# A change to a kernel

A Trainium2 kernel in raw Bass. Each change is traced through the code before it is run; then its result is given, and at the end why.

## The inputs

The reference program's inputs, by name, type and shape:

~~~text
L0_attn_x: float32 [8, 256, 256]
L0_attn_w_qkv: float32 [768, 256]
L0_attn_w_lr: float32 [6, 256]
L0_attn_w_o: float32 [256, 256]
L0_attn_w0: float32 [2, 128, 128]
L0_attn_w1: float32 [2, 128, 128]
L0_attn_w2: float32 [2, 128, 128]
L0_attn_o_norm_w: float32 [128]
L0_ffn_gate_w: float32 [16, 256]
L0_ffn_w13: float32 [16, 352, 256]
L0_ffn_w2: float32 [16, 256, 176]
L0_ffn_sw13: float32 [704, 256]
L0_ffn_sw2: float32 [256, 352]
L0_c: float32 [8, 256]
L0_wmod: float32 [256, 1536]
~~~

## The kernel

This version passes the check below. Parts that the changes do not touch are left out, as marked.

~~~python
import math
import struct
from contextlib import ExitStack
import concourse.bass as bass
from concourse import mybir
F32 = mybir.dt.float32
F32R = mybir.dt.float32r
BF16 = mybir.dt.bfloat16
ALU = mybir.AluOpType
ACT = mybir.ActivationFunctionType
AX = mybir.AxisListType
P = 128
B, L, D = 8, 256, 256
T = B * L
NT = T // P
TPB = L // P
BLK = 512
NBLK = T // BLK
KC = D // P
NH, HD = 2, 128
QKV = 3 * D
NLR = 3 * NH
NMAT = B * NH * 3
MPG = BLK // P
NGRP = NMAT // MPG
E, I, TOPK = 16, 176, 6
IS = 2 * I
ROWS = E * I + IS
CH = -(-ROWS // P)
CPG = 5
NWG = CH // CPG
SPLITS = 3
CROWS = E + 1
WCOLS = KC * 2 * P + D
LN_EPS = 1e-5
L2_EPS = 1e-5
BASE_LR = 0.01
BASE_LR_INV = BASE_LR + math.log(-math.expm1(-BASE_LR))
NS_COEFFS = [(4.0848, -6.8946, 2.927), (3.9505, -6.3029, 2.6377), (3.7418, -5.5913, 2.3037),
# ... lines 40 to 45 stand in the diff
    return struct.unpack("<f", struct.pack("<I", bits))[0]
NS = [tuple(as_bf16(v) for v in abc) for abc in NS_COEFFS]
def build(nc, x_d, c_d, wmod_d, qkvw_d, w02_d, w1_d, wnat_d, wo_d, onw_d, gate_d, sel_d, ident_d, moew_d, out_d):
    ctx = ExitStack()
    with ctx:
# ... lines 51 to 53 left out
        def region(nbytes):
            at = top[0]
# ... lines 56 to 58 left out
        def at(name, shape, dt, offset):
            return nc.alloc_sbuf_tensor_at(name, shape, dt, offset=offset)
        def sb(name, shape, dt):
            n = 1
            for s in shape[1:]:
                n *= s
            return at(name, shape, dt, region(n * (2 if dt == BF16 else 4)))
        K16 = T * 2 * 4
        R_x = region(K16)
        R_q = region(K16)
        R_k = region(K16)
        R_v = region(K16)
        R_qT = region(K16)
# ... lines 72 to 77 stand in the diff
        x = at("x", [P, NT, D], F32, R_x)
        qk = at("qk", [P, 2 * NH, NT, P], F32, R_q)
        v = at("v", [P, NH, NT, P], F32, R_v)
        qT = at("qT", [P, NH, T], F32, R_qT)
        kT = at("kT", [P, NH, T], F32, R_kT)
        vT = at("vT", [P, NH, T], F32, R_vT)
        h1T = at("h1T", [P, KC, T], F32, R_dw)
# ... lines 85 to 94 stand in the diff
        wlo = [at("wlo0", [P, CPG, WCOLS], F32R, R_v), at("wlo1", [P, CPG, WCOLS], F32R, R_x)]
        def carve(start, names):
            made, where = [], start
            for name, shape, dt in names:
                n = 2 if dt == BF16 else 4
                for s in shape[1:]:
                    n *= s
                made.append(at(name, shape, dt, where))
                where += (n + 31) // 32 * 32
            return made, where
        (wmod, xn, sq, ohot, garow, gaab, gasg), end = carve(R_tmp, [
            ("wmod", [P, KC, 6 * D], F32), ("xn", [P, 4, D], F32), ("sq", [P, 2, BLK], F32), ("ohot", [B, B, P], F32),
            ("garow", [B, D], F32), ("gaab", [B, D], F32), ("gasg", [B, D], F32)])
        assert end <= R_wo
        (qkvw,), end = carve(R_qT, [("qkvw", [P, KC, QKV + NLR], F32)])
        assert end <= R_kT
        (woT, wnat), end = carve(end, [("woT", [P, NH, D], F32), ("wnat", [P, 6, P], F32)])
        assert end <= R_kT
        names = [(f"{n}{i}", [P, 4, P], F32) for i in range(2) for n in ("s_", "hid", "dhb", "dgb", "kl0", "kl2", "vl1")]
        tb, end = carve(R_tmp, names + [("sg", [P, 4, P], F32), ("u", [P, 4, P], F32)])
# ... lines 115 to 133 stand in the diff
        identb = sb("identb", [P, P], BF16)
        aI = sb("aI", [P, NS_STEPS, P], BF16)
        ones = sb("ones", [P, P], F32)
        w02 = sb("w02", [P, NH, 2 * P], F32)
        w1s = sb("w1s", [P, NH, P], F32)
        gatew = sb("gatew", [P, KC, E], F32)
        sel = sb("sel", [SPLITS * CROWS, CH, P], BF16)
        c3T = sb("c3T", [SPLITS * CROWS, T], BF16)
        cT = sb("cT", [P, KC, B], F32)
        scT = sb("scT", [P, KC, B], F32)
        modc = sb("modc", [P, 6, KC, B], F32)
# ... lines 145 to 147 left out
        eps = sb("eps", [P, 1], F32)
        zero = sb("zero", [P, 1], F32)
        wss = sb("wss", [P, 6], F32)
# ... lines 151 to 156 stand in the diff
        lra = sb("lra", [P, NT, NLR], F32)
        lrs = sb("lrs", [P, NT, NLR], F32)
        lrq = sb("lrq", [P, NT, NLR], F32)
        lrp = sb("lrp", [P, NT, NLR], F32)
        lr = sb("lr", [P, NT, NLR], F32)
        fss = sb("fss", [P, NMAT], F32)
# ... lines 163 to 169 stand in the diff
        mx = sb("mx", [P, NT], F32)
        sm = sb("sm", [P, NT], F32)
        junk = sb("junk", [P, P], F32)
        banks = [ctx.enter_context(nc.psum_tensor(f"ps{i}", [P, 2 * BLK], F32)) for i in range(4)]
        def bank(i):
            return banks[i // 2][:, (i % 2) * BLK:(i % 2 + 1) * BLK]
        S = {n: sem(n) for n in (
            "ld_x0", "ld_x1", "ld_mod", "ld_qkv", "ld_c", "ld_wn", "ld_w", "ld_sel", "ld_raw0", "ld_raw1", "st_out",
            "const", "silu_c", "mod_ps", "mod_sb", "mod_ok", "ohot_ok", "ga_ps", "ga_sb", "ga_ok", "gb_ps", "gb_done", "wn_ss",
            "stat1", "stat", "sd", "rs_ok", "xn_ok", "tr_ps", "h1_ok",
            "qkv_ps", "qk_sb", "v_sb", "sq_ok", "ss_ok", "nrm", "nrm_ok", "sc_k", "sc_q", "at_ps", "at_sb_a", "at_sb_v",
            "lr_z", "lr_e", "lr_c", "lr_ok",
# ... lines 182 to 190 stand in the diff
        def bc(ap, n):
            return ap.to_broadcast(list(ap.shape[:-1]) + [n])
# ... lines 193 to 202 left out
        def c3_ps(blk):
            return bank(4 + blk % 2).bitcast(BF16)[0:SPLITS * CROWS, 0:BLK]
# ... lines 205 to 223 left out
        def _(po):
# ... lines 225 to 228 left out
            for t in range(NT):
                q_t = qk[:, 0:NH, t, :]
                po.tensor_tensor(q_t, q_t, bc(rn[:, 0:NH, t:t + 1], P), ALU.mult).then_inc(S["sc_q"], 1)
            po.wait_ge(S["lr_ok"], 1)
            po.wait_ge(S["sc_k"], NT)
            for b in range(B):
                i, t = b % 2, b * TPB
                if b >= 2:
                    po.wait_ge(S["dw_ps"], b - 1)
                for h in range(NH):
                    for dst, j in ((kl0, 0), (kl2, 2)):
                        out = dst[i][:, :, :].rearrange("p (t h) d -> p t h d", h=NH)[:, :, h, :]
                        po.tensor_tensor(out, qk[:, NH + h, t:t + TPB, :], bc(lr[:, t:t + TPB, 3 * h + j:3 * h + j + 1], P),
# ... lines 242 to 248 stand in the diff
                        po.wait_ge(S["x_init"], NGRP)
# ... lines 250 to 256 stand in the diff
                po.tensor_copy(whi[wg % 2][:, c, :], raw[:, j % 2, :]).then_inc(S["w_hi"], 1)
# ... lines 258 to 263 stand in the diff
            ac.dma_start(ident[:, :], ident_d).then_inc(S["ld_qkv"], 16)
            ac.dma_start(qkvw[:, :, :], qkvw_d).then_inc(S["ld_qkv"], 16)
            ac.wait_ge(S["const"], 3)
            ac.wait_ge(S["ld_c"], 16)
            ac.activation(scT[:, :, :], cT[:, :, :], ACT.Silu, bias=zero[:, :]).then_inc(S["silu_c"], 1)
            ac.wait_ge(S["ld_wn"], 48)
            for m in range(6):
                if m:
                    ac.wait_ge(S["wn_ss"], m)
                ac.activation(junk[:, :], wnat[:, m, :], ACT.Square, bias=zero[:, :], accum_out=wss[:, m:m + 1]).then_inc(S["wn_ss"], 1)
            ac.wait_ge(S["wn_ss"], 6)
            ac.activation(wss[:, :], wss[:, :], ACT.Sqrt, bias=zero[:, :]).then_inc(S["wn_ss"], 1)
# ... lines 276 to 278 left out
            for n in range(NBLK * KC):
                blk, c = divmod(n, KC)
                ac.wait_ge(S["tr_ps"], n + 1)
                for i in range(BLK // L):
                    b = blk * (BLK // L) + i
                    ac.activation(h1T[:, c, b * L:(b + 1) * L], bank(n % 4)[:, i * L:(i + 1) * L], ACT.Identity,
                                  scale=modc[:, CA, c, b:b + 1], bias=modc[:, SA, c, b:b + 1]).then_inc(S["h1_ok"], 1)
            for t in range(NT):
                ac.wait_ge(S["qkv_ps"], t + 1)
                ac.activation(qk[:, :, t, :], bank(4 + t % 2).rearrange("p (a d) -> p a d", d=P), ACT.Silu,
                              bias=zero[:, :]).then_inc(S["qk_sb"], 1)
                ac.activation(v[:, :, t, :], bank(6 + t % 2)[:, 0:NH * HD].rearrange("p (a d) -> p a d", d=P), ACT.Silu,
                              bias=zero[:, :]).then_inc(S["v_sb"], 1)
# ... lines 292 to 315 left out
            for b in range(B):
# ... lines 317 to 323 left out
                for tl in range(TPB):
                    for h in range(NH):
                        ac.activation(vl1[i][:, tl * NH + h, :], v[:, h, t + tl, :], ACT.Copy,
                                      scale=lr[:, t + tl, 3 * h + 1:3 * h + 2]).then_inc(S["b_vl"], 1)
# ... lines 328 to 336 left out
            for g in range(NGRP):
                ac.wait_ge(S["t_ps"], g + 1)
                ac.activation(XT[:, g * MPG:(g + 1) * MPG, :], xt_ps(g), ACT.Copy).then_inc(S["t_sb"], 1)
            for r in range(NGRP * NS_STEPS + 2):
                n = r
                if n < NGRP * NS_STEPS:
# ... lines 343 to 345 left out
                    ac.activation(Ar[:, n % 2, :], bank(n % 2), ACT.Copy, scale=NS[n // NGRP][1]).then_inc(S["a_sb"], 1)
                n = r - 2
                if n >= 0:
                    g = n % NGRP
# ... lines 350 to 397 stand in the diff
                ac.wait_ge(S["c3_ps"], blk + 1)
                ac.activation(c3T[:, blk * BLK:(blk + 1) * BLK], c3_ps(blk), ACT.Copy).then_inc(S["c3T_ok"], 1)
            NU = NWG * NBLK * CPG
            def high(n):
                ac.wait_ge(S["e_p"], n + 1)
                if n >= 3:
                    ac.wait_ge(S["e_dn"], n - 2)
                ac.activation(ahi[:, n % 3, :], pm[:, n % 3, :], ACT.Copy).then_inc(S["e_hi"], 1)
            for n in range(NU):
                ac.wait_ge(S["e_up"], n + 1)
# ... lines 408 to 414 left out
        def _(pe_):
            mm = pe_.matmul
# ... lines 417 to 485 left out
            for b in range(B):
# ... lines 487 to 492 left out
                for tl in range(TPB):
                    for h in range(NH):
                        tok = (b * TPB + tl) * P
# ... lines 496 to 502 left out
            pe_.wait_ge(S["f_ss"], NMAT)
            mm(bank(0)[:, 0:NMAT], ones[:, :], fss[:, :], start=True, stop=True).then_inc(S["f_ps"], 1)
            pe_.wait_ge(S["dw_sb"], NH * B)
            for g in range(NGRP):
                pe_.wait_ge(S["x_init"], g + 1)
                if g >= 2:
                    pe_.wait_ge(S["t_sb"], g - 1)
                for a in range(MPG):
# ... lines 511 to 517 stand in the diff
                    pe_.wait_ge(S["t_sb"], n + 1)
                    if n >= 2:
                        pe_.wait_ge(S["a_sb"], n - 1)
                    elif n == 0:
                        pe_.wait_ge(S["f_sd"], 1)
                    for a in range(MPG):
# ... lines 524 to 548 left out
                if 0 <= n < NR - NGRP:
                    g, m = n % NGRP, NGRP + n
                    pe_.wait_ge(S["x_sb"], n + 1)
                    pe_.wait_ge(S["t_sb"], m - 1)
# ... lines 553 to 652 stand in the diff
                pe_.wait_ge(S["e_lo"], n + 1)
                if c == 0 and n:
                    pe_.wait_ge(S["y_acc"], 2 * KC * (n // CPG))
                for f in range(KC):
                    cols = slice(KC * 2 * P + f * P, KC * 2 * P + (f + 1) * P)
                    hi, lo = whi[wg % 2][:, c, cols], wlo[wg % 2][:, c, cols]
# ... lines 659 to 689 stand in the diff
                ve.tensor_scalar(aI[:, k, :], ident[:, :], NS[k][0], None, ALU.mult).then_inc(S["const"], 1)
            ve.tensor_copy(ohot[:, :, :], bc(ident[0:B, 0:B].rearrange("p (b o) -> p b o", o=1), P)).then_inc(S["ohot_ok"], 1)
            for t in range(NT):
                if t % 8 == 0:
                    ve.wait_ge(S["ld_x0" if t == 0 else "ld_x1"], 16)
                ve.bn_stats(st[:, t, :], x[:, t, :]).then_inc(S["stat1"], 1)
            for t in range(NT):
                ve.wait_ge(S["stat1"], t + 1)
                ve.bn_aggr(mv[:, t, :], st[:, t, :]).then_inc(S["stat"], 1)
            ve.wait_ge(S["mod_ps"], 1)
            ve.tensor_copy(modc[:, :, :, :], bank(4)[:, 0:6 * KC * B].rearrange("p (j c b) -> p j c b", j=6, c=KC)).then_inc(S["mod_sb"], 1)
# ... lines 701 to 775 left out
            for b in range(B):
# ... lines 777 to 790 left out
                ve.tensor_tensor(dgb[i][:, :, :], dgb[i][:, :, :], dh_ps(i), ALU.mult).then_inc(S["b_dg"], 1)
# ... lines 792 to 795 left out
            ve.tensor_scalar(fnb[:, :], fnb[:, :], 1e-7, None, ALU.add).then_inc(S["f_b"], 1)
            ve.wait_ge(S["f_b"], 1)
            ve.reciprocal(finv[:, :], fnb[:, :]).then_inc(S["f_inv"], 1)
            ve.wait_ge(S["f_inv"], 1)
            for g in range(NGRP):
# ... lines 801 to 807 stand in the diff
                    if n >= 2:
                        ve.wait_ge(S["x_ps"], n - 1)
                    _, b_, c_ = NS[n // NGRP]
                    ve.scalar_tensor_tensor(out=Br[:, n % 2, :], in0=bank(2 + n % 2), scalar=c_ / (b_ * b_), in1=Ar[:, n % 2, :],
                                            op0=ALU.mult, op1=ALU.add).then_inc(S["b_sb"], 1)
                n = r - 3
                if 0 <= n < NR - NGRP:
# ... lines 815 to 879 stand in the diff
            def rstep(ins):
                nonlocal n_r
# ... lines 882 to 888 stand in the diff
            rstep(ve.tensor_reduce(sm[:, :], ex[:, :, :], AX.X, ALU.add))
            rstep(ve.reciprocal(sm[:, :], sm[:, :]))
            rstep(ve.tensor_tensor(pe[:, :, 0:E], ex[:, :, :], col(sm), ALU.mult))
            rstep(ve.memset(pe[:, :, E:E + 2], -1.0))
            for t in range(NT):
                ins = ve.max(top8[:, t, :], pe[:, t, 0:E])
# ... lines 895 to 911 left out
            ve.tensor_copy(c3[:, :, 2 * CROWS:2 * CROWS + E], r2[:, :, :]).then_inc(S["c3_ok"], 1)
            NU = NWG * NBLK * CPG
            def low(n):
# ... lines 915 to 917 left out
                ve.tensor_tensor(alo[:, n % 2, :], pm[:, n % 3, :], ahi[:, n % 3, :].bitcast(F32), ALU.subtract).then_inc(S["e_lo"], 1)
            def add_y(q):
                blk = q % NBLK
                ve.wait_ge(S["e_dn"], (q + 1) * CPG)
                for c in range(KC):
                    for i in range(BLK // L):
                        b = blk * (BLK // L) + i
# ... lines 925 to 931 stand in the diff
                if n < NU:
                    ve.wait_ge(S["e_sg"], n + 1)
                    if n >= 2:
                        ve.wait_ge(S["e_p"], n - 1)
                    ve.tensor_tensor(am[:, n % 2, :], sgm[:, n % 2, :], bank(2 + n % 2), ALU.mult).then_inc(S["e_a"], 1)
# ... lines 937 to 939 left out
                    ve.tensor_tensor(pm[:, n % 3, :], am[:, n % 2, :], bank(4 + n % 2), ALU.mult).then_inc(S["e_p"], 1)
                if 1 <= n <= NU:
                    low(n - 1)
def kernel(**inputs):
# ... lines 944 to 955 left out
    down = np.concatenate([a["L0_ffn_w2"].transpose(0, 2, 1).reshape(E * I, D), a["L0_ffn_sw2"].T, pad])
# ... lines 957 to 961 left out
    sel = np.zeros((SPLITS * CROWS, CH * P), np.float32)
# ... lines 963 to 986 left out
~~~

## The check

Each version is built for the chip and then run in the instruction-level simulator with its race detector on. The run must end, and the outputs must be finite and agree with the reference within bounds. A version can fail by a data race, a semaphore race, a deadlock, NaN or inf, wrong values, a read of memory that it has not written, or a refusal by the build. The simulator fills memory that was never written with NaN and refuses most reads of bytes that still belong to an earlier tile. The race detector takes semaphore waits and drains, with what follows from them, as order. Queue order serves between TensorE's matmuls and transposes, except in the row-tile case below; on another engine it does not order a compute instruction's write after an earlier compute instruction's read, whatever the distance. It also counts as data races, when nothing orders them, two engines on one PSUM bank and 32-partition quadrant, reads included; two matmuls from different row tiles of one tiling mode into one bank and quadrant; and two Pool instructions in which different Q7 cores both read or both write the same 16 partitions, the cores being counted from each operand's start partition. A wait on an engine's compute instruction covers its earlier compute instructions. Most reads of SBUF or PSUM bytes last written under another tensor's name are refused, padding included.

## Change 1, to the kernel above

~~~diff
--- before.py
+++ after.py
@@ -40,6 +40,7 @@
              (2.8769, -3.1427, 1.2046), (2.8366, -3.0525, 1.2012)]
 NS_STEPS = len(NS_COEFFS)
 SA, CA, GA, SB_, CB, GB = range(6)
+LG0 = BLK // 4
 def as_bf16(v):
     bits = struct.unpack("<I", struct.pack("<f", v))[0]
     bits = (bits + 0x7FFF + ((bits >> 16) & 1)) & 0xFFFF0000
@@ -72,6 +73,7 @@
         R_kT = region(K16)
         R_vT = region(K16)
         R_dw = region(NMAT * P * 4)
+        R_x1T = R_kT + NMAT * P * 4
         R_tmp = region(32768)
         R_wo = region(B * NH * D * 4)
         assert R_k == R_q + K16 and R_vT == R_kT + K16
@@ -85,10 +87,10 @@
         dw = at("dw", [P, NMAT, P], F32, R_dw)
         X = at("X", [P, NMAT, P], BF16, R_q)
         WT = at("WT", [P, NMAT, P], F32, R_kT)
-        oT = at("oT", [P, NH, T], F32, R_dw)
         h2T = at("h2T", [P, KC, T], F32, R_qT)
-        x1T = at("x1T", [P, KC, T], F32, R_kT)
-        h2hi = at("h2hi", [P, KC, T], F32R, R_vT)
+        x1T = at("x1T", [P, KC, T], F32, R_x1T)
+        h2hi = at("h2hi", [P, KC, T], F32R, R_x1T + K16)
+        assert R_x1T + 2 * K16 == R_dw + NMAT * P * 4
         h2lo = at("h2lo", [P, KC, T], F32R, R_q)
         wog = at("wog", [P, B, NH, D], F32, R_wo)
         whi = [at("whi0", [P, CPG, WCOLS], F32R, R_k), at("whi1", [P, CPG, WCOLS], F32R, R_wo)]
@@ -115,19 +117,20 @@
         assert end <= R_wo
         s_sb, hid, dhb, dgb, kl0, kl2, vl1 = ([tb[i], tb[7 + i]] for i in range(7))
         sg, u = tb[14], tb[15]
-        (XT, Ar, Br, wsq), end = carve(R_tmp, [
-            ("XT", [P, NMAT, P], BF16), ("Ar", [P, 2, BLK], BF16), ("Br", [P, 2, BLK], BF16), ("wsq", [P, 2, BLK], F32)])
+        (XT, Ar, Br), end = carve(R_tmp, [
+            ("XT", [P, NMAT, P], BF16), ("Ar", [P, 2, BLK], BF16), ("Br", [P, 2, BLK], BF16)])
         assert end <= R_wo
-        (g_sb, gh, osq), end = carve(R_tmp, [
-            ("g_sb", [P, 2, NH, L], F32), ("gh", [P, 2, NH, L], F32), ("osq", [P, 2, NH, L], F32)])
+        (g_sb, gh, osq, oT), end = carve(R_tmp, [
+            ("g_sb", [P, 2, NH, L], F32), ("gh", [P, 2, NH, L], F32), ("osq", [P, 2, NH, L], F32), ("oT", [P, 2, NH, L], F32)])
+        assert end <= R_tmp + 20480
         (ex, pe, top8, rep, msk, cmb, r1, r2, c3), end = carve(R_tmp, [
             ("ex", [P, NT, E], F32), ("pe", [P, NT, E + 2], F32), ("top8", [P, NT, 8], F32),
             ("rep", [P, NT, E + 2], F32), ("msk", [P, NT, E], F32), ("cmb", [P, NT, E], F32),
             ("r1", [P, NT, E], F32), ("r2", [P, NT, E], F32), ("c3", [P, NT, SPLITS * CROWS], BF16)])
-        (sgm, am, pm, ahi, alo), end = carve(R_dw, [
+        (sgm, am, pm, ahi, alo), end = carve(R_kT, [
             ("sgm", [P, 2, BLK], F32), ("am", [P, 2, BLK], F32), ("pm", [P, 3, BLK], F32)] + [
             ("ahi", [P, 3, BLK], F32R), ("alo", [P, 2, BLK], F32R)])
-        assert end <= R_tmp
+        assert end <= R_x1T
         (raw,), end = carve(R_tmp + 20480, [("raw", [P, 2, WCOLS], F32)])
         assert end <= R_wo
         ident = sb("ident", [P, P], F32)
@@ -151,6 +154,7 @@
         st = sb("st", [P, NT, 6], F32)
         mv = sb("mv", [P, NT, 2], F32)
         rstd = sb("rstd", [P, NT], F32)
+        var2 = sb("var2", [P, NT], F32)
         ss = sb("ss", [P, 2 * NH, NT], F32)
         rn = sb("rn", [P, 2 * NH, NT], F32)
         lrz = sb("lrz", [P, NT, NLR], F32)
@@ -163,7 +167,11 @@
         fnb = sb("fnb", [P, NMAT], BF16)
         finv = sb("finv", [P, NMAT], F32)
         rows = sb("rows", [P, NMAT], F32)
-        rows2 = sb("rows2", [P, NMAT], F32)
+        rowsn = sb("rowsn", [P, NMAT], F32)
+        rowsi = sb("rowsi", [P, NMAT], F32)
+        half = sb("half", [P, 6], F32)
+        mhalf = sb("mhalf", [P, 4], F32)
+        mone = sb("mone", [P, 6], F32)
         wsc = sb("wsc", [P, B, 6], F32)
         oss = sb("oss", [P, NT * NH], F32)
         rr = sb("rr", [P, NT * NH], F32)
@@ -182,9 +190,9 @@
             "up_ps", "sig", "b_sg", "b_u", "b_ds", "b_dhb", "b_hid", "b_t", "b_dg", "b_kl", "b_vl", "dw_ps", "dw_sb",
             "xb_ok", "f_ss",
             "f_ps", "f_sd", "f_b", "f_inv", "x_init", "t_ps", "t_sb", "a_ps", "a_sb", "b_ps", "b_sb", "x_ps", "x_sb",
-            "w_ok", "wt_ps", "wt_sb", "wsq_ok", "rss_ps", "rss_sd", "rss_v", "w_scale",
-            "gh_ps", "g_ok", "gh_ok", "o_ps", "o_ok", "osq_ok", "oss_ps", "oss_sd", "rr_ok", "y_ps", "x1a", "x1_ok",
-            "x1t_ps", "x1t_ok", "stat2", "sd2", "rs2_ok", "xn2_ok", "tr2_ps", "h2_ok", "hi_ok", "lo_ok",
+            "w_ok", "wt_ps", "wt_sb", "rss_ok", "ws_chain", "w_scale",
+            "gh_ps", "g_ok", "gh_ok", "o_ps", "o_ok", "osq_ok", "oss_ps", "oss_v", "rr_ok", "y_ps", "x1a", "x1_ok",
+            "x1t_ps", "x1t_ok", "stat2", "agg2", "var2", "rs2_ok", "xn2_ok", "tr2_ps", "h2_ok", "hi_ok", "lo_ok",
             "lg_ps", "rt", "rt_ex", "c3_ok", "c3_ps", "c3T_ok",
             "w_hi", "w_prep", "e_up", "e_sg", "e_a", "e_p", "e_hi", "e_lo", "e_dn", "y_acc")}
         block = ctx.enter_context(nc.Block())
@@ -242,7 +250,7 @@
                                          ALU.mult).then_inc(S["b_kl"], 1)
                 po.wait_ge(S["b_u"], b + 1)
                 po.tensor_tensor(u[:, :, :], s_sb[i][:, :, :], u[:, :, :], ALU.subtract).then_inc(S["b_ds"], 1)
-            for j in range(CH):
+            def split_weights(j):
                 wg, c = divmod(j, CPG)
                 if c == 0:
                     if wg == 0:
@@ -250,7 +258,7 @@
                         po.wait_ge(S["dw_ps"], B)
                     elif wg == 1:
                         po.wait_ge(S["y_ps"], NT)
-                        po.wait_ge(S["tr2_ps"], NBLK * KC)
+                        po.wait_ge(S["tr2_ps"], B)
                     else:
                         po.wait_ge(S["e_dn"], (wg - 1) * NBLK * CPG)
                 po.wait_ge(S[f"ld_raw{j % 2}"], 16 * (j // 2 + 1))
@@ -258,6 +266,39 @@
                 po.wait_ge(S["w_hi"], j + 1)
                 po.tensor_tensor(wlo[wg % 2][:, c, :], raw[:, j % 2, :], whi[wg % 2][:, c, :].bitcast(F32),
                                  ALU.subtract).then_inc(S["w_prep"], 1)
+            for j in range(CPG):
+                split_weights(j)
+            for g in range(NGRP):
+                po.wait_ge(S["x_sb"], NGRP * (NS_STEPS - 1) + g + 1)
+                wv = dw[:, g * MPG:(g + 1) * MPG, :]
+                po.tensor_tensor(wv, wv, X[:, g * MPG:(g + 1) * MPG, :], ALU.add).then_inc(S["w_ok"], 1)
+            def row_scales(b):
+                m = slice(6 * b, 6 * b + 6)
+                po.wait_ge(S["rss_ok"], 6 * (b + 1))
+                po.tensor_tensor(rowsn[:, m], rows[:, m], half[:, :], ALU.pow).then_inc(S["ws_chain"], 1)
+                po.wait_ge(S["ws_chain"], 3 * b + 1)
+                po.tensor_scalar(rowsi[:, m], rowsn[:, m], L2_EPS, None, ALU.add).then_inc(S["ws_chain"], 1)
+                po.wait_ge(S["ws_chain"], 3 * b + 2)
+                po.tensor_tensor(rowsn[:, m], rowsi[:, m], mone[:, :], ALU.pow).then_inc(S["ws_chain"], 1)
+                po.wait_ge(S["ws_chain"], 3 * b + 3)
+                po.tensor_tensor(wsc[:, b, :], rowsn[:, m], wss[:, :], ALU.mult).then_inc(S["w_scale"], 1)
+            po.wait_ge(S["const"], 6)
+            po.wait_ge(S["wn_ss"], 7)
+            row_scales(0)
+            row_scales(1)
+            for s in range(B + 1):
+                b = s - 1
+                if b >= 0:
+                    po.wait_ge(S["oss_v"], b + 1)
+                    po.tensor_tensor(rr[:, 4 * b:4 * b + 4], oss[:, 4 * b:4 * b + 4], mhalf[:, :], ALU.pow).then_inc(S["rr_ok"], 1)
+                if s + 2 < B:
+                    row_scales(s + 2)
+                if b >= 0:
+                    t = TPB * b
+                    po.wait_ge(S["var2"], b + 1)
+                    po.tensor_tensor(rstd[:, t:t + TPB], var2[:, t:t + TPB], mhalf[:, 0:TPB], ALU.pow).then_inc(S["rs2_ok"], 1)
+            for j in range(CPG, CH):
+                split_weights(j)
         @block.scalar
         def _(ac):
             ac.dma_start(x[:, 0:NT // 2, :], x_d[:, 0:NT // 2, :]).then_inc(S["ld_x0"], 16)
@@ -350,48 +391,50 @@
                     ac.wait_ge(S["x_ps"], n + 1)
                     ac.activation(X[:, g * MPG:(g + 1) * MPG, :], bank(4 + n % 2).rearrange("p (a d) -> p a d", d=P),
                                   ACT.Copy).then_inc(S["x_sb"], 1)
-            for g in range(NGRP):
-                ac.wait_ge(S["wt_sb"], g + 1)
-                if g >= 2:
-                    ac.wait_ge(S["rss_ps"], g - 1)
-                ac.activation(wsq[:, g % 2, :].rearrange("p (a d) -> p a d", d=P), WT[:, g * MPG:(g + 1) * MPG, :],
-                              ACT.Square, bias=zero[:, :]).then_inc(S["wsq_ok"], 1)
-            ac.wait_ge(S["rss_ps"], NGRP)
-            ac.activation(rows[:, :], bank(0)[:, 0:NMAT], ACT.Sqrt, bias=zero[:, :]).then_inc(S["rss_sd"], 1)
-            ac.wait_ge(S["w_scale"], 1)
-            def squares(b):
-                ac.wait_ge(S["o_ok"], NH * (b + 1))
-                if b >= 2:
-                    ac.wait_ge(S["oss_ps"], b - 1)
-                ac.activation(osq[:, b % 2, :, :], oT[:, :, b * L:(b + 1) * L], ACT.Square, bias=zero[:, :]).then_inc(S["osq_ok"], 1)
-            for b in range(B):
-                ac.wait_ge(S["gh_ps"], b + 1)
-                if b >= 2:
-                    ac.wait_ge(S["gh_ok"], NH * (b - 1))
-                for h in range(NH):
-                    ac.activation(g_sb[:, b % 2, h, :], bank(b % 2)[:, h * L:(h + 1) * L], ACT.Silu,
-                                  scale=wsc[:, b, 3 * h:3 * h + 1], bias=zero[:, :]).then_inc(S["g_ok"], 1)
-                if b >= 1:
-                    squares(b - 1)
-            squares(B - 1)
-            ac.wait_ge(S["oss_ps"], B)
-            ac.activation(oss[:, :], bank(6)[:, 0:NT * NH], ACT.Sqrt, scale=1.0 / HD, bias=eps[:, :]).then_inc(S["oss_sd"], 1)
-            for n in range(NBLK * KC):
-                blk, c = divmod(n, KC)
-                ac.wait_ge(S["x1t_ps"], n + 1)
-                ac.activation(x1T[:, c, blk * BLK:(blk + 1) * BLK], bank(4 + n % 2), ACT.Copy).then_inc(S["x1t_ok"], 1)
-            ac.wait_ge(S["stat2"], 2 * NT)
-            ac.activation(rstd[:, :], mv[:, :, 1], ACT.Sqrt, bias=eps[:, :]).then_inc(S["sd2"], 1)
-            for n in range(NBLK * KC):
-                blk, c = divmod(n, KC)
-                ac.wait_ge(S["tr2_ps"], n + 1)
-                for i in range(BLK // L):
-                    b = blk * (BLK // L) + i
-                    ac.activation(h2T[:, c, b * L:(b + 1) * L], bank(n % 4)[:, i * L:(i + 1) * L], ACT.Identity,
-                                  scale=modc[:, CB, c, b:b + 1], bias=modc[:, SB_, c, b:b + 1]).then_inc(S["h2_ok"], 1)
-                ac.wait_ge(S["h2_ok"], 2 * (n + 1))
-                ac.activation(h2hi[:, c, blk * BLK:(blk + 1) * BLK], h2T[:, c, blk * BLK:(blk + 1) * BLK],
-                              ACT.Copy).then_inc(S["hi_ok"], 1)
+            def row_squares(b):
+                ac.wait_ge(S["w_ok"], (6 * b + 5) // MPG + 1)
+                for m in range(6 * b, 6 * b + 6):
+                    if m:
+                        ac.wait_ge(S["rss_ok"], m)
+                    ac.activation(junk[:, :], dw[:, m, :], ACT.Square, bias=zero[:, :], accum_out=rows[:, m:m + 1]).then_inc(S["rss_ok"], 1)
+            row_squares(0)
+            row_squares(1)
+            for s in range(B + 3):
+                b = s - 1
+                if 0 <= b < B:
+                    ac.wait_ge(S["o_ps"], b + 1)
+                    if b >= 2:
+                        ac.wait_ge(S["oss_ps"], b - 1)
+                    for h in range(NH):
+                        ac.activation(osq[:, b % 2, h, :], bank(4)[:, h * L:(h + 1) * L], ACT.Square,
+                                      scale=wsc[:, b, 3 * h + 1:3 * h + 2], bias=zero[:, :]).then_inc(S["osq_ok"], 1)
+                b = s
+                if b < B:
+                    ac.wait_ge(S["gh_ps"], b + 1)
+                    ac.wait_ge(S["w_scale"], b + 1)
+                    if b >= 2:
+                        ac.wait_ge(S["gh_ok"], NH * (b - 1))
+                    for h in range(NH):
+                        ac.activation(g_sb[:, b % 2, h, :], bank(2)[:, h * L:(h + 1) * L], ACT.Silu,
+                                      scale=wsc[:, b, 3 * h:3 * h + 1], bias=zero[:, :]).then_inc(S["g_ok"], 1)
+                b = s - 3
+                if b >= 0:
+                    tok = slice(b * L, (b + 1) * L)
+                    ac.wait_ge(S["tr2_ps"], b + 1)
+                    ac.wait_ge(S["wt_ps"], NGRP)
+                    for c in range(KC):
+                        ac.activation(h2T[:, c, tok], bank(1)[:, c * L:(c + 1) * L], ACT.Identity,
+                                      scale=modc[:, CB, c, b:b + 1], bias=modc[:, SB_, c, b:b + 1]).then_inc(S["h2_ok"], 1)
+                    ac.wait_ge(S["h2_ok"], KC * (b + 1))
+                    ac.activation(h2hi[:, :, tok], h2T[:, :, tok], ACT.Copy).then_inc(S["hi_ok"], 1)
+                for b in (2 * s + 2, 2 * s + 3):
+                    if b < B:
+                        row_squares(b)
+                b = s - 2
+                if 0 <= b < B:
+                    ac.wait_ge(S["x1t_ps"], b + 1)
+                    ac.wait_ge(S["rss_ok"], NMAT)
+                    ac.activation(x1T[:, :, b * L:(b + 1) * L], bank(6).rearrange("p (c t) -> p c t", c=KC), ACT.Copy).then_inc(S["x1t_ok"], 1)
             ac.wait_ge(S["rt"], 2)
             ac.activation(ex[:, :, :], ex[:, :, :], ACT.Exp, bias=zero[:, :]).then_inc(S["rt_ex"], 1)
             for blk in range(NBLK):
@@ -511,7 +554,7 @@
                     last = pe_.transpose(xt_ps(g)[:, a, :], X[:, g * MPG + a, :], identb[:, :])
                 last.then_inc(S["t_ps"], 1)
             NR = NGRP * NS_STEPS
-            for r in range(NR + 3):
+            for r in range(NR + 4):
                 n = r
                 if n < NR:
                     g = n % NGRP
@@ -553,100 +596,83 @@
                     for a in range(MPG):
                         last = pe_.transpose(xt_ps(m)[:, a, :], X[:, g * MPG + a, :], identb[:, :])
                     last.then_inc(S["t_ps"], 1)
-            def row_norms(g):
-                pe_.wait_ge(S["wsq_ok"], g + 1)
-                for a in range(MPG):
-                    m = g * MPG + a
-                    last = mm(bank(0)[:, m:m + 1], wsq[:, g % 2, a * P:(a + 1) * P], ones[:, 0:1], start=True, stop=True)
-                last.then_inc(S["rss_ps"], 1)
-            for g in range(NGRP):
-                pe_.wait_ge(S["w_ok"], g + 1)
-                if g >= 4:
-                    pe_.wait_ge(S["wt_sb"], g - 3)
-                elif g >= 2:
-                    pe_.wait_ge(S["x_sb"], NR)
-                else:
-                    pe_.wait_ge(S["t_sb"], NR)
-                for a in range(MPG):
-                    last = pe_.transpose(bank([6, 7, 4, 5][g % 4])[:, a * P:(a + 1) * P], dw[:, g * MPG + a, :], ident[:, :])
-                last.then_inc(S["wt_ps"], 1)
-                if g >= 2:
-                    row_norms(g - 2)
-            row_norms(NGRP - 2)
-            row_norms(NGRP - 1)
-            pe_.wait_ge(S["rss_sd"], 1)
+                n = r - 4
+                if n >= NR - NGRP:
+                    g = n % NGRP
+                    pe_.wait_ge(S["w_ok"], g + 1)
+                    if g >= 2:
+                        pe_.wait_ge(S["wt_sb"], g - 1)
+                    else:
+                        pe_.wait_ge(S["t_sb"], NR)
+                    for a in range(MPG):
+                        last = pe_.transpose(bank(6 + g % 2)[:, a * P:(a + 1) * P], dw[:, g * MPG + a, :], ident[:, :])
+                    last.then_inc(S["wt_ps"], 1)
+            pe_.wait_ge(S["x_sb"], NR)
             pe_.wait_ge(S["wt_sb"], NGRP)
-            def outputs(b):
-                pe_.wait_ge(S["gh_ok"], NH * (b + 1))
-                if b >= 2:
-                    pe_.wait_ge(S["o_ok"], NH * (b - 1))
-                for h in range(NH):
-                    last = mm(bank(4 + b % 2)[:, h * L:(h + 1) * L], WT[:, b * 6 + 3 * h + 1, :], gh[:, b % 2, h, :], start=True, stop=True)
-                last.then_inc(S["o_ps"], 1)
-            def out_squares(b):
-                pe_.wait_ge(S["osq_ok"], b + 1)
-                for tl in range(TPB):
+            for s in range(B + 4):
+                b = s - 1
+                if 0 <= b < B:
+                    pe_.wait_ge(S["gh_ok"], NH * (b + 1))
+                    if b >= 1:
+                        pe_.wait_ge(S["o_ok"], NH * b)
+                        pe_.wait_ge(S["osq_ok"], NH * b)
                     for h in range(NH):
-                        col = (b * TPB + tl) * NH + h
-                        last = mm(bank(6)[:, col:col + 1], osq[:, b % 2, h, tl * P:(tl + 1) * P], ones[:, 0:1], start=True, stop=True)
-                last.then_inc(S["oss_ps"], 1)
-            for b in range(B + 2):
+                        last = mm(bank(4)[:, h * L:(h + 1) * L], WT[:, b * 6 + 3 * h + 1, :], gh[:, b % 2, h, :], start=True, stop=True)
+                    last.then_inc(S["o_ps"], 1)
+                b = s
                 if b < B:
-                    if b >= 2:
-                        pe_.wait_ge(S["gh_ok"], NH * (b - 1))
+                    if b >= 1:
+                        pe_.wait_ge(S["gh_ok"], NH * b)
                     for h in range(NH):
-                        for o, j in ((bank(b % 2), 0), (bank(2 + b % 2), 2)):
+                        for o, j in ((bank(2), 0), (bank(3), 2)):
                             last = mm(o[:, h * L:(h + 1) * L], WT[:, b * 6 + 3 * h + j, :], qT[:, h, b * L:(b + 1) * L], start=True, stop=True)
                     last.then_inc(S["gh_ps"], 1)
-                if 1 <= b <= B:
-                    outputs(b - 1)
-                if b >= 2:
-                    out_squares(b - 2)
-            def x1_turned(blk):
-                pe_.wait_ge(S["x1_ok"], 4 * (blk + 1))
-                for c in range(KC):
-                    n = blk * KC + c
-                    if n >= 2:
-                        pe_.wait_ge(S["x1t_ok"], n - 1)
-                    for i in range(4):
-                        last = pe_.transpose(bank(4 + n % 2)[:, i * P:(i + 1) * P], x[:, blk * 4 + i, c * P:(c + 1) * P], ident[:, :])
+                b = s - 2
+                if 0 <= b < B:
+                    pe_.wait_ge(S["x1_ok"], TPB * (b + 1))
+                    if b >= 1:
+                        pe_.wait_ge(S["x1t_ok"], b)
+                    for c in range(KC):
+                        for tl in range(TPB):
+                            last = pe_.transpose(bank(6)[:, c * L + tl * P:c * L + (tl + 1) * P], x[:, b * TPB + tl, c * P:(c + 1) * P], ident[:, :])
                     last.then_inc(S["x1t_ps"], 1)
-            pe_.wait_ge(S["o_ok"], NH * B)
-            for t in range(NT):
-                if t >= 4:
-                    pe_.wait_ge(S["x1_ok"], t - 3)
-                for h in range(NH):
-                    last = mm(bank(t % 4)[:, h * D:(h + 1) * D], oT[:, h, t * P:(t + 1) * P], wog[:, t // TPB, h, :], start=True, stop=True)
-                last.then_inc(S["y_ps"], 1)
-                if t % 4 == 3 and t > 4:
-                    x1_turned(t // 4 - 1)
-            x1_turned(NBLK - 1)
-            pe_.wait_ge(S["x1_ok"], NT)
-            for n in range(NBLK * KC):
-                blk, c = divmod(n, KC)
-                pe_.wait_ge(S["xn2_ok"], 4 * (blk + 1))
-                if n >= 4:
-                    pe_.wait_ge(S["h2_ok"], 2 * (n - 3))
-                for i in range(4):
-                    last = pe_.transpose(bank(n % 4)[:, i * P:(i + 1) * P], x[:, blk * 4 + i, c * P:(c + 1) * P], ident[:, :])
-                last.then_inc(S["tr2_ps"], 1)
-            for t in range(NT):
-                if t % 4 == 0:
-                    pe_.wait_ge(S["h2_ok"], 4 * (t // 4 + 1))
-                for c in range(KC):
-                    last = mm(bank(7)[:, t * E:(t + 1) * E], h2T[:, c, t * P:(t + 1) * P], gatew[:, c, :], start=(c == 0), stop=(c == KC - 1))
-            last.then_inc(S["lg_ps"], 1)
-            pe_.wait_ge(S["c3_ok"], 1)
-            pe_.wait_ge(S["x1t_ok"], NBLK * KC)
-            for blk in range(NBLK):
-                if blk >= 2:
-                    pe_.wait_ge(S["c3T_ok"], blk - 1)
-                for i in range(4):
-                    last = pe_.transpose(c3_ps(blk)[:, i * P:(i + 1) * P], c3[:, blk * 4 + i, :], identb[:, :])
-                last.then_inc(S["c3_ps"], 1)
-            pe_.wait_ge(S["c3T_ok"], NBLK)
-            pe_.wait_ge(S["rt"], 1)
-            pe_.wait_ge(S["ld_sel"], 16)
+                b = s - 4
+                if b >= 0:
+                    pe_.wait_ge(S["h2_ok"], KC * (b + 1))
+                    if 1 <= s - 1 < B:
+                        pe_.wait_ge(S["oss_v"], s - 1)
+                    for t in range(b * TPB, (b + 1) * TPB):
+                        for c in range(KC):
+                            last = mm(bank(7)[:, LG0 + t * E:LG0 + (t + 1) * E], h2T[:, c, t * P:(t + 1) * P], gatew[:, c, :], start=(c == 0), stop=(c == KC - 1))
+                    last.then_inc(S["lg_ps"], 1)
+                b = s - 1
+                if 0 <= b < B:
+                    pe_.wait_ge(S["osq_ok"], NH * (b + 1))
+                    if b >= 1:
+                        pe_.wait_ge(S["oss_v"], b)
+                    for tl in range(TPB):
+                        for h in range(NH):
+                            col = (b * TPB + tl) * NH + h
+                            last = mm(bank(7)[:, col:col + 1], osq[:, b % 2, h, tl * P:(tl + 1) * P], ones[:, 0:1], start=True, stop=True)
+                    last.then_inc(S["oss_ps"], 1)
+                    pe_.wait_ge(S["o_ok"], NH * (b + 1))
+                    for tl in range(TPB):
+                        t = b * TPB + tl
+                        if b >= 1:
+                            pe_.wait_ge(S["x1_ok"], t - 1)
+                        for h in range(NH):
+                            last = mm(bank(5 * tl)[:, h * D:(h + 1) * D], oT[:, b % 2, h, tl * P:(tl + 1) * P], wog[:, b, h, :], start=True, stop=True)
+                        last.then_inc(S["y_ps"], 1)
+                b = s - 2
+                if 0 <= b < B:
+                    pe_.wait_ge(S["xn2_ok"], TPB * (b + 1))
+                    if b >= 1:
+                        pe_.wait_ge(S["h2_ok"], KC * b)
+                    for c in range(KC):
+                        for tl in range(TPB):
+                            last = pe_.transpose(bank(1)[:, c * L + tl * P:c * L + (tl + 1) * P], x[:, b * TPB + tl, c * P:(c + 1) * P], ident[:, :])
+                    last.then_inc(S["tr2_ps"], 1)
+            pe_.wait_ge(S["x1t_ok"], B)
             NU = NWG * NBLK * CPG
             def down(n):
                 wg, blk, c = n // (NBLK * CPG), n // CPG % NBLK, n % CPG
@@ -659,31 +685,51 @@
                     for k, (w_, a_) in enumerate(((hi, ahi[:, n % 3, :]), (lo, ahi[:, n % 3, :]), (hi, alo[:, n % 2, :]))):
                         last = mm(bank(6 + f), w_, a_, start=(c == 0 and k == 0), stop=(c == CPG - 1 and k == 2))
                 last.then_inc(S["e_dn"], 1)
-            for n in range(NU + 2):
+            def up(n):
+                wg, blk, c = n // (NBLK * CPG), n // CPG % NBLK, n % CPG
+                tok = slice(blk * BLK, (blk + 1) * BLK)
+                if blk == 0:
+                    pe_.wait_ge(S["w_prep"], wg * CPG + c + 1)
+                if wg == 0 and c == 0:
+                    pe_.wait_ge(S["lo_ok"], BLK // L * (blk + 1))
+                if n >= 2:
+                    pe_.wait_ge(S["e_p"], n - 1)
+                for part in range(2):
+                    o = bank(2 * part + n % 2)
+                    for kc in range(KC):
+                        cols = slice(kc * 2 * P + part * P, kc * 2 * P + (part + 1) * P)
+                        hi, lo = whi[wg % 2][:, c, cols], wlo[wg % 2][:, c, cols]
+                        for k, (w_, a_) in enumerate(((hi, h2hi), (lo, h2hi), (hi, h2lo))):
+                            mm(o, w_, a_[:, kc, tok], start=(kc == 0 and k == 0), stop=(kc == KC - 1 and k == 2))
+            def combine(n):
+                wg, blk, c = n // (NBLK * CPG), n // CPG % NBLK, n % CPG
+                mm(bank(4 + n % 2), sel[:, wg * CPG + c, :], c3T[:, blk * BLK:(blk + 1) * BLK], start=True, stop=True).then_inc(S["e_up"], 1)
+            up(0)
+            up(1)
+            pe_.wait_ge(S["c3_ok"], 1)
+            for blk in range(NBLK):
+                if blk >= 2:
+                    pe_.wait_ge(S["c3T_ok"], blk - 1)
+                for i in range(4):
+                    last = pe_.transpose(c3_ps(blk)[:, i * P:(i + 1) * P], c3[:, blk * 4 + i, :], identb[:, :])
+                last.then_inc(S["c3_ps"], 1)
+            pe_.wait_ge(S["c3T_ok"], NBLK)
+            pe_.wait_ge(S["ld_sel"], 16)
+            combine(0)
+            combine(1)
+            for n in range(2, NU + 2):
                 if n < NU:
-                    wg, blk, c = n // (NBLK * CPG), n // CPG % NBLK, n % CPG
-                    tok = slice(blk * BLK, (blk + 1) * BLK)
-                    if blk == 0:
-                        pe_.wait_ge(S["w_prep"], wg * CPG + c + 1)
-                    if wg == 0 and c == 0:
-                        pe_.wait_ge(S["lo_ok"], KC * (blk + 1))
-                    if n >= 2:
-                        pe_.wait_ge(S["e_p"], n - 1)
-                    for part in range(2):
-                        o = bank(2 * part + n % 2)
-                        for kc in range(KC):
-                            cols = slice(kc * 2 * P + part * P, kc * 2 * P + (part + 1) * P)
-                            hi, lo = whi[wg % 2][:, c, cols], wlo[wg % 2][:, c, cols]
-                            for k, (w_, a_) in enumerate(((hi, h2hi), (lo, h2hi), (hi, h2lo))):
-                                mm(o, w_, a_[:, kc, tok], start=(kc == 0 and k == 0), stop=(kc == KC - 1 and k == 2))
-                    mm(bank(4 + n % 2), sel[:, wg * CPG + c, :], c3T[:, tok], start=True, stop=True).then_inc(S["e_up"], 1)
-                if n >= 2:
-                    down(n - 2)
+                    up(n)
+                    combine(n)
+                down(n - 2)
         @block.vector
         def _(ve):
             ve.memset(zero[:, :], 0.0).then_inc(S["const"], 1)
             ve.memset(eps[:, :], LN_EPS).then_inc(S["const"], 1)
             ve.memset(ones[:, :], 1.0).then_inc(S["const"], 1)
+            ve.memset(half[:, :], 0.5).then_inc(S["const"], 1)
+            ve.memset(mhalf[:, :], -0.5).then_inc(S["const"], 1)
+            ve.memset(mone[:, :], -1.0).then_inc(S["const"], 1)
             ve.wait_ge(S["ld_qkv"], 32)
             ve.tensor_copy(identb[:, :], ident[:, :]).then_inc(S["const"], 1)
             for k in range(NS_STEPS):
@@ -801,7 +847,7 @@
                 Xg = X[:, g * MPG:(g + 1) * MPG, :]
                 ve.tensor_tensor(Xg, Xg, bc(finv[:, g * MPG:(g + 1) * MPG].rearrange("p (a o) -> p a o", o=1), P), ALU.mult).then_inc(S["x_init"], 1)
             NR = NGRP * NS_STEPS
-            for r in range(NR + 3):
+            for r in range(NR + 5):
                 n = r - 1
                 if 0 <= n < NR:
                     ve.wait_ge(S["b_ps"], n + 1)
@@ -815,65 +861,63 @@
                     g, m = n % NGRP, NGRP + n
                     ve.wait_ge(S["t_ps"], m + 1)
                     ve.tensor_copy(XT[:, g * MPG:(g + 1) * MPG, :], xt_ps(m)).then_inc(S["t_sb"], 1)
-                elif n >= NR - NGRP:
+                n = r - 5
+                if n >= NR - NGRP:
                     g = n % NGRP
-                    ve.wait_ge(S["x_sb"], n + 1)
-                    wv = dw[:, g * MPG:(g + 1) * MPG, :]
-                    ve.tensor_tensor(wv, wv, X[:, g * MPG:(g + 1) * MPG, :], ALU.add).then_inc(S["w_ok"], 1)
-            for g in range(NGRP):
-                ve.wait_ge(S["wt_ps"], g + 1)
-                ve.tensor_copy(WT[:, g * MPG:(g + 1) * MPG, :], bank([6, 7, 4, 5][g % 4]).rearrange("p (a d) -> p a d", d=P)).then_inc(S["wt_sb"], 1)
-            ve.wait_ge(S["rss_sd"], 1)
-            ve.tensor_scalar(rows[:, :], rows[:, :], L2_EPS, None, ALU.add).then_inc(S["rss_v"], 1)
-            ve.wait_ge(S["rss_v"], 1)
-            ve.reciprocal(rows2[:, :], rows[:, :]).then_inc(S["rss_v"], 1)
-            ve.wait_ge(S["rss_v"], 2)
-            ve.wait_ge(S["wn_ss"], 7)
-            ve.tensor_tensor(wsc[:, :, :], rows2[:, :].rearrange("p (b j) -> p b j", j=6),
-                             wss[:, :].rearrange("p (o j) -> p o j", o=1).to_broadcast([P, B, 6]), ALU.mult).then_inc(S["w_scale"], 1)
-            ve.wait_ge(S["w_scale"], 1)
-            def o_out(b):
-                ve.wait_ge(S["o_ps"], b + 1)
-                for h in range(NH):
-                    ve.tensor_scalar(oT[:, h, b * L:(b + 1) * L], bank(4 + b % 2)[:, h * L:(h + 1) * L], wsc[:, b, 3 * h + 1:3 * h + 2],
-                                     None, ALU.mult).then_inc(S["o_ok"], 1)
-            for b in range(B):
-                ve.wait_ge(S["g_ok"], NH * (b + 1))
-                if b >= 2:
-                    ve.wait_ge(S["o_ps"], b - 1)
-                for h in range(NH):
-                    ve.scalar_tensor_tensor(out=gh[:, b % 2, h, :], in0=bank(2 + b % 2)[:, h * L:(h + 1) * L], scalar=wsc[:, b, 3 * h + 2:3 * h + 3],
-                                            in1=g_sb[:, b % 2, h, :], op0=ALU.mult, op1=ALU.mult).then_inc(S["gh_ok"], 1)
-                if b >= 1:
-                    o_out(b - 1)
-            o_out(B - 1)
-            ve.wait_ge(S["oss_sd"], 1)
-            ve.reciprocal(rr[:, :], oss[:, :]).then_inc(S["rr_ok"], 1)
-            ve.wait_ge(S["rr_ok"], 1)
-            for t in range(NT):
-                ve.wait_ge(S["y_ps"], t + 1)
-                ve.scalar_tensor_tensor(out=x[:, t, :], in0=bank(t % 4)[:, 0:D], scalar=rr[:, t * NH:t * NH + 1], in1=x[:, t, :],
-                                        op0=ALU.mult, op1=ALU.add).then_inc(S["x1a"], 1)
-                ve.wait_ge(S["x1a"], t + 1)
-                ve.scalar_tensor_tensor(out=x[:, t, :], in0=bank(t % 4)[:, D:2 * D], scalar=rr[:, t * NH + 1:t * NH + 2], in1=x[:, t, :],
-                                        op0=ALU.mult, op1=ALU.add).then_inc(S["x1_ok"], 1)
-                ve.wait_ge(S["x1_ok"], t + 1)
-                ve.bn_stats(st[:, t, :], x[:, t, :]).then_inc(S["stat2"], 1)
-            for t in range(NT):
-                ve.wait_ge(S["stat2"], NT)
-                ve.bn_aggr(mv[:, t, :], st[:, t, :]).then_inc(S["stat2"], 1)
-            ve.wait_ge(S["sd2"], 1)
-            ve.reciprocal(rstd[:, :], rstd[:, :]).then_inc(S["rs2_ok"], 1)
-            ve.wait_ge(S["rs2_ok"], 1)
-            ve.wait_ge(S["x1t_ps"], NBLK * KC)
-            for t in range(NT):
-                ve.tensor_scalar(x[:, t, :], x[:, t, :], mv[:, t, 0:1], rstd[:, t:t + 1], ALU.subtract, ALU.mult).then_inc(S["xn2_ok"], 1)
-            for n in range(NBLK * KC):
-                blk, c = divmod(n, KC)
-                ve.wait_ge(S["hi_ok"], n + 1)
-                tok = slice(blk * BLK, (blk + 1) * BLK)
-                ve.tensor_tensor(h2lo[:, c, tok], h2T[:, c, tok], h2hi[:, c, tok].bitcast(F32), ALU.subtract).then_inc(S["lo_ok"], 1)
-            lg = bank(7)[:, 0:NT * E].rearrange("p (t e) -> p t e", e=E)
+                    ve.wait_ge(S["wt_ps"], g + 1)
+                    ve.tensor_copy(WT[:, g * MPG:(g + 1) * MPG, :], bank(6 + g % 2).rearrange("p (a d) -> p a d", d=P)).then_inc(S["wt_sb"], 1)
+            for s in range(B + 3):
+                b = s - 1
+                if 0 <= b < B:
+                    ve.wait_ge(S["o_ps"], b + 1)
+                    if b >= 2:
+                        ve.wait_ge(S["y_ps"], TPB * (b - 1))
+                    for h in range(NH):
+                        ve.tensor_scalar(oT[:, b % 2, h, :], bank(4)[:, h * L:(h + 1) * L], wsc[:, b, 3 * h + 1:3 * h + 2],
+                                         None, ALU.mult).then_inc(S["o_ok"], 1)
+                b = s
+                if b < B:
+                    ve.wait_ge(S["w_scale"], b + 1)
+                    if b >= 2:
+                        ve.wait_ge(S["o_ps"], b - 1)
+                    for h in range(NH):
+                        ve.wait_ge(S["g_ok"], NH * b + h + 1)
+                        ve.scalar_tensor_tensor(out=gh[:, b % 2, h, :], in0=bank(3)[:, h * L:(h + 1) * L], scalar=wsc[:, b, 3 * h + 2:3 * h + 3],
+                                                in1=g_sb[:, b % 2, h, :], op0=ALU.mult, op1=ALU.mult).then_inc(S["gh_ok"], 1)
+                b = s - 1
+                if 0 <= b < B:
+                    cols = slice(4 * b, 4 * b + 4)
+                    ve.wait_ge(S["oss_ps"], b + 1)
+                    ve.tensor_scalar(oss[:, cols], bank(7)[:, cols], 1.0 / HD, LN_EPS, ALU.mult, ALU.add).then_inc(S["oss_v"], 1)
+                b = s - 2
+                if 0 <= b < B:
+                    ve.wait_ge(S["rs2_ok"], b + 1)
+                    ve.wait_ge(S["x1t_ps"], b + 1)
+                    for t in range(b * TPB, (b + 1) * TPB):
+                        ve.tensor_scalar(x[:, t, :], x[:, t, :], mv[:, t, 0:1], rstd[:, t:t + 1], ALU.subtract, ALU.mult).then_inc(S["xn2_ok"], 1)
+                b = s - 1
+                if 0 <= b < B:
+                    ve.wait_ge(S["rr_ok"], b + 1)
+                    tiles = range(b * TPB, (b + 1) * TPB)
+                    for h, done in enumerate(("x1a", "x1_ok")):
+                        for t in tiles:
+                            ve.wait_ge(S["y_ps"] if h == 0 else S["x1a"], t + 1)
+                            ve.scalar_tensor_tensor(out=x[:, t, :], in0=bank(5 * (t % TPB))[:, h * D:(h + 1) * D], scalar=rr[:, t * NH + h:t * NH + h + 1],
+                                                    in1=x[:, t, :], op0=ALU.mult, op1=ALU.add).then_inc(S[done], 1)
+                    for t in tiles:
+                        ve.wait_ge(S["x1_ok"], t + 1)
+                        ve.bn_stats(st[:, t, :], x[:, t, :]).then_inc(S["stat2"], 1)
+                    for t in tiles:
+                        ve.wait_ge(S["stat2"], t + 1)
+                        ve.bn_aggr(mv[:, t, :], st[:, t, :]).then_inc(S["agg2"], 1)
+                    ve.wait_ge(S["agg2"], TPB * (b + 1))
+                    ve.tensor_scalar(var2[:, b * TPB:(b + 1) * TPB], mv[:, b * TPB:(b + 1) * TPB, 1], LN_EPS, None, ALU.add).then_inc(S["var2"], 1)
+                b = s - 3
+                if b >= 0:
+                    ve.wait_ge(S["hi_ok"], b + 1)
+                    tok = slice(b * L, (b + 1) * L)
+                    ve.tensor_tensor(h2lo[:, :, tok], h2T[:, :, tok], h2hi[:, :, tok].bitcast(F32), ALU.subtract).then_inc(S["lo_ok"], 1)
+            lg = bank(7)[:, LG0:LG0 + NT * E].rearrange("p (t e) -> p t e", e=E)
             def col(ap):
                 return bc(ap[:, :].rearrange("p (t o) -> p t o", o=1), E)
             n_r = 0
@@ -882,7 +926,7 @@
                 n_r += 1
                 ins.then_inc(S["rt"], 1)
                 ve.wait_ge(S["rt"], n_r)
-            ve.wait_ge(S["lg_ps"], 1)
+            ve.wait_ge(S["lg_ps"], B)
             rstep(ve.tensor_reduce(mx[:, :], lg, AX.X, ALU.max))
             rstep(ve.tensor_tensor(ex[:, :, :], lg, col(mx), ALU.subtract))
             ve.wait_ge(S["rt_ex"], 1)
@@ -925,7 +969,7 @@
                         y = x1T[:, c, b * L:(b + 1) * L]
                         ve.scalar_tensor_tensor(out=y, in0=bank(6 + c)[:, i * L:(i + 1) * L], scalar=modc[:, GB, c, b:b + 1], in1=y,
                                                 op0=ALU.mult, op1=ALU.add).then_inc(S["y_acc"], 1)
-            ve.wait_ge(S["x1t_ok"], NBLK * KC)
+            ve.wait_ge(S["x1t_ok"], B)
             for n in range(NU + 3):
                 if n >= 3 and (n - 3) % CPG == CPG - 1:
                     add_y((n - 3) // CPG)
~~~

### Trace

1. Hunks in order.
- `LG0 = 128`; `R_x1T = R_kT + 24576` (NMAT = 48).
- `x1T` moves to `R_x1T`, `h2hi` to `R_x1T + K16`; the long `oT` goes.
- `wsq` goes; a two-slot `oT` is carved after `osq`; `sgm..alo` move to `R_kT`.
- New: `var2`, `rowsn`, `rowsi`, `half`, `mhalf`, `mone`; semaphores `rss_ok`, `ws_chain`, `oss_v`, `agg2`, `var2`.
- Pool: `split_weights`, the `dw + X` add, `row_scales`, `rr` and `rstd` by `ALU.pow`.
- ScalarE: `row_squares`; a loop over s reading bank 4 (`osq`), 2, 1, 6.
- TensorE: `dw` transposes folded into the NS loop (banks 6, 7); a loop over s on banks 4, 2/3, 6, 7, 0/5, 1; `up`/`combine` split.
- VectorE: three memsets on `const`; `WT` copies; a loop over s reading banks 4, 3, 7, 0/5; `lg` at `LG0`; `lg_ps` and `x1t_ok` waits to B.

2. Layout. `x1T` starts at `R_kT + 24576`, `h2hi` at `R_kT + 40960`, ending at `R_kT + 57344`. `R_dw + 24576 = R_kT + 32768 + 24576 = R_kT + 57344`; the assert holds. `x1T` covers the first 8192 bytes of `dw` (matrices 0 to 15), `h2hi` matrices 16 to 47. `sgm..alo` take 12 × 2048 = 24576 bytes, ending exactly at `R_x1T`. `g_sb, gh, osq, oT` take 4 × 4096 = 16384, under 20480. New small tensors add a few hundred bytes; the limit is in left-out lines.

3. Are `dw`'s readers done before `x1T` and `h2hi` overwrite it? The `x1T` copy waits `rss_ok >= NMAT` (ScalarE's squares) and `x1t_ps`, which follows the `dw` transposes on TensorE. At s=2, `row_squares(6), (7)` are issued just above, so 48 is reachable. The `h2hi` write at s=3 follows that wait and `wt_ps >= NGRP`. Closed by those lines. `sgm` over `WT`: written after `e_up`, which follows all TensorE reads of `WT`.

4. `const`. VectorE now increments: zero 1, eps 2, ones 3, half 4, mhalf 5, mone 6, identb 7, aI 8 to 12. Pool's `wait_ge(S["const"], 6)` covers `mone`. ScalarE's wait on 3 still covers `ones`. TensorE uses `identb` and `aI` only after its waits on `x_init`, a later VectorE increment that covers both; the diff does not alter these.

5. Pool's add. `x_sb >= 12·4 + g + 1` is the last NS step of group g, n = 48+g. TensorE at r = 52 (n = 48, g = 0) waits `w_ok >= 1` and `t_sb >= 60`; VectorE's last `t_sb` copy is m = 59 at its r = 50. Before the add Pool runs `split_weights(0..4)`, needing `x_init`, `dw_ps` and the raw loads; the DMA issue is left out. `row_scales(b)`: `ws_chain` counts 3b+1..3b+3 in call order 0, 1, 2..7, each wait met by the instruction just above. All operands start at partition 0, so the Q7 cores keep their own partitions. Whether `ALU.pow` is accepted in a Pool `tensor_tensor`, the Trainium skill does not say.

6. Bank 4, the output matmul. TensorE at s=1, b=0 writes `bank(4)[:, h*L:(h+1)*L]` and increments `o_ps` to 1. Two readers follow.
ScalarE, s=1, b=0:
`ac.wait_ge(S["o_ps"], b + 1)`, then `ac.activation(osq[:, b % 2, h, :], bank(4)[:, h * L:(h + 1) * L], ACT.Square, ...)`.
VectorE, s=1, b=0:
`ve.wait_ge(S["o_ps"], b + 1)`, then `ve.tensor_scalar(oT[:, b % 2, h, :], bank(4)[:, h * L:(h + 1) * L], ...)`.
Both read columns 0:256 and 256:512 of bank 4 on all 128 partitions, so all four quadrants.

7. Does anything order these two reads? ScalarE's waits before its read: `w_ok`, `rss_ok`, at s=0 `gh_ps >= 1` and `w_scale >= 1`, then `o_ps >= 1`. `o_ps = 1` follows `gh_ok >= 2`, VectorE's s=0 work, which precedes its bank 4 reads. No wait on `o_ok` appears on ScalarE; the old `ac.wait_ge(S["o_ok"], NH * (b + 1))` left with `squares`, which read `oT` from SBUF. VectorE's waits before its read: `w_scale >= 1`, `g_ok >= 2` (ScalarE's s=0 Silu, earlier than the squares), `o_ps >= 1`. No wait on `osq_ok` appears on VectorE. At b=3 the extras are `oss_ps >= 2` and `y_ps >= 4`, both about b=1; at b=7, `oss_ps >= 6` and `y_ps >= 12`, about b=5. None links the two engines for the same b. TensorE waits on both `o_ok >= NH*b` and `osq_ok >= NH*b` before rewriting, which protects the write only. The Trainium skill, "PSUM — Partial Sum Buffer", states that two engines on one bank and quadrant at once collide, a ScalarE read against a VectorE read included, and the check counts the same pair. The pair is unordered on every trip, first at b=0.

8. Is s=1 reached? ScalarE s=0: `gh_ps >= 1` (TensorE needs `x_sb >= 60`, `wt_sb >= 12`), `w_scale >= 1` (Pool needs `rss_ok >= 6`, given by `row_squares(0)` after `w_ok >= 2`). VectorE s=0 gets `g_ok` 1, 2 and gives `gh_ok = 2`. ScalarE then runs `row_squares(2), (3)` with `w_ok >= 5, 6`, given before `row_scales(0)`. TensorE s=1 issues the bank 4 matmuls. No cycle stands in the way.

9. Other banks. Banks 2 and 3 are single-buffered: TensorE waits `gh_ok >= NH*b`, and each `gh` waits `g_ok`, so ScalarE's bank 2 read is covered transitively. Bank 7 holds `oss` columns 0:32 and logits 128:384: the logit matmuls at s wait `oss_v >= s-1`; VectorE's next read (b = s-1) waits `oss_ps >= s`, issued after the logits. At s=9, b=5, the last read (b=7) was covered through `xn2_ok >= 14`.

10. Correcting step 9's last line: `xn2_ok >= 14` is waited at the end of s=8 (b=6). VectorE's s=8 order puts the `oss` read for b=7 before `xn2` for b=6, so the cover holds. Bank 6: `x1t_ok >= b`. Bank 1: `h2_ok >= KC*b`. Banks 0/5: `x1_ok >= t-1`; t=2 needs 1, t=3 needs 2, each the last read of the bank.

11. SBUF aliasing and values. `g_sb`, `gh` over `XT`/`Ar` come after `gh_ps`, behind `x_sb >= NR`. `h2T` over `qT` for tokens b at s=b+3: `tr2_ps >= b+1` follows the `qT` reads of b. `osq` = (wsc·o)² equals the former square of `oT`; `rr` = (ss/HD + eps)^-0.5 and `rstd` = (var + eps)^-0.5 match the old forms. `up(0)` waits `lo_ok >= 2` and writes banks 0, 2; `up(1)` banks 1, 3, after `h2_ok >= 16` at s=11.

12. Weighing. The unordered ScalarE and VectorE reads of bank 4 exist on every schedule and are met at b=0 of the output stage. A build refusal of Pool `pow`, or an earlier fault from the shifted `const` counts, rests on nothing printed. The forecast is a data race, a PSUM bank conflict on bank 4.

Verdict before the run: it fails with a data race (chance of passing: 4 in 100).

### Result

The version failed with a data race.

~~~text
PsumBankConflict: PSUM bank conflict (core 0): Activation READ(ps2) and the earlier DVE READ(ps2) both use PSUM bank 4, partitions 0-31, and nothing orders them: the earlier instruction is DVE instruction #360 and engine Activation is only synchronized with DVE instructions through #358.
Prior Instruction I-7539 : DVE TensorScalarPtr out=[dt.float32@oT_100_set+256:[[1024, 128], [1, 256]]] in=[dt.float32@ps2_set+256:[[1024, 128], [1, 256]], dt.float32@wsc_155_set+4:[[48, 128], [1, 1]]] op0=AluOpType.mult reverse0=False op1=AluOpType.bypass reverse1=False apply_transpose=False is_tensor_scalar_addr=False is_scalar_tensor_tensor=False is_tensor_tensor_scan=False negate_second_output=False  update:S[o_ok]++1
Current Instruction I-1253 : ACT Activation wait:S[o_ps]>=1 out=[dt.float32@osq_99_set:[[1024, 128], [1, 256]]] in=[dt.float32@ps2_set:[[1024, 128], [1, 256]], dt.float32@zero_132_set:[[1, 128], [1, 1]], dt.float32@wsc_155_set+1:[[48, 128], [1, 1]], 0] func=ActivationFunctionType.Square  update:S[osq_ok]++1
~~~

## Trying a fix

Steps 6 and 7 found it: DVE #360 is the h=1 `oT` read of `ps2`, bank 4, and Activation, synchronized through #358, starts its `osq` read there after `o_ps` alone. Restoring the removed `o_ok` wait on ScalarE supplies the order.

~~~diff
--- before.py
+++ after.py
@@ -404,4 +404,5 @@
                 if 0 <= b < B:
                     ac.wait_ge(S["o_ps"], b + 1)
+                    ac.wait_ge(S["o_ok"], NH * (b + 1))
                     if b >= 2:
                         ac.wait_ge(S["oss_ps"], b - 1)
~~~

With `o_ok >= NH * (b + 1)`, both VectorE reads of bank 4 for this b precede both squares. The next bank write already waits on `osq_ok`, covering the next VectorE read. The new risk is a cycle, but VectorE's `oT` work opens trip s and needs `o_ps`, `y_ps` and its finished trip s-1, never ScalarE's trip s. No space changes. A later hidden fault in the token stage remains possible, though the other banks and aliases recount clean. Chance of passing: 84 in 100.

The patched version passed the check.

The run confirms that the `o_ok` wait removes the conflict and that no deadlock follows in the simulator; the patched version was not run on a chip. The patch cures the fault. It gives up the overlap of the two bank 4 reads, which is the fault itself, and keeps the rest of the change. VectorE could instead wait `osq_ok >= NH * (b + 1)` before its `oT` read; no run tested that.

## Why change 1 failed

The readers of one PSUM bank and quadrant on two engines must be ordered against each other; the Trainium skill, "PSUM — Partial Sum Buffer", counts read against read and disjoint columns too. Before the change `squares` waited on `o_ok` and read `oT` from SBUF, so VectorE alone read the output matmul's result from PSUM.

On a chip, overlapping reads raise status 1004 and mostly return wrong data, by that page (not run).

The trace in hindsight. The bank 4 conflict was decided in step 7, which listed each engine's waits and found none linking the two reads that step 6 quoted. One detail of step 11 is false, without bearing on the result: `g_sb` and `gh` take the first 8192 bytes of `R_tmp` and so lie over `XT` (12288 bytes) alone; it is `oT`, at 12288 to 16384, that lies over `Ar` and `Br`. Step 5 rested on left-out DMA issue and on whether Pool accepts `ALU.pow`, step 2 on a left-out space limit. The failing version built, and the patched version keeps all these lines and passed, which settles those doubts for the build and the simulator; Pool `pow` on a chip is not run.

To carry over. When a change moves an engine's read from an SBUF copy to the PSUM bank itself, list every engine that reads or writes that bank and quadrant, and check that waits order any two accesses from different engines, two reads included; a shared wait on the matmul's semaphore does not order its readers against each other.
